# A change to a kernel

A Trainium2 kernel in Tile. Each change is traced through the code before it is run; then its result is given, and at the end why.

## The inputs

The reference program's inputs, by name, type and shape:

~~~text
x: float32 [2708, 256]
adj: int32 [2708, 2708]
L0_gnn_W: float32 [256, 256]
L0_gnn_a: float32 [512]
L0_ffn_Wg: float32 [256, 8]
L0_ffn_bg: float32 [8]
L0_ffn_W1: float32 [8, 256, 1024]
L0_ffn_b1: float32 [8, 1024]
L0_ffn_W2: float32 [8, 1024, 256]
L0_ffn_b2: float32 [8, 256]
L1_gnn_W_gcn: float32 [255, 255]
L1_gnn_W_att: float32 [256, 256]
L1_gnn_a_att: float32 [512, 1]
L1_ffn_gate_w: float32 [256, 16]
L1_ffn_gate_b: float32 [16]
L1_ffn_w1: float32 [16, 256, 512]
L1_ffn_b1: float32 [16, 512]
L1_ffn_w2: float32 [16, 512, 256]
L1_ffn_b2: float32 [16, 256]
L1_ffn_gamma: float32 [256]
L1_ffn_beta: float32 [256]
~~~

## The kernel

This version passes the check below. Parts that the changes do not touch are left out, as marked.

~~~python
import math
from contextlib import ExitStack
import concourse.bass as bass
import concourse.tile as tile
from concourse import mybir
from concourse.masks import make_identity
from concourse._compat import with_exitstack
F32 = mybir.dt.float32
F32R = mybir.dt.float32r
F8 = mybir.dt.float8e4
BF16 = mybir.dt.bfloat16
ET = mybir.EngineType
LANDED = mybir.DependencyInfo(mybir.DependencyClass.Sync, mybir.DependencyReason.DATA)
I32 = mybir.dt.int32
AF = mybir.ActivationFunctionType
OP = mybir.AluOpType
AX = mybir.AxisListType
PSUM = bass.MemoryType.PSUM
DRAM = bass.MemoryType.DRAM
P = 128
LN_EPS = 1e-5
TINY = 2.0 ** -100
MIN_NORM = 1e-15
THETA_EPS = 2.0 ** -23
LEAST = math.acosh(1.0 + THETA_EPS)
LN_TABLE = "natural_log_exp_and_others"
TANH_TABLE = "exp_and_others"
class Turns:
    def __init__(self):
        self.now, self.due = 0, []
    def start(self, piece, after=0):
        self.due.append([self.now + after, piece])
    def step(self):
        for entry in list(self.due):
            if entry[0] <= self.now:
                wait = next(entry[1], None)
                if wait is None:
                    self.due.remove(entry)
                else:
                    entry[0] = self.now + wait
        self.now += 1
    def finish(self):
        while self.due:
            self.now = max(self.now, min(entry[0] for entry in self.due))
            self.step()
@with_exitstack
def kernel_body(
    ctx: ExitStack,
# ... lines 49 to 65 left out
    L1_ffn_b1: bass.AP,
    L1_ffn_w2: bass.AP,
    L1_ffn_b2: bass.AP,
    L1_ffn_gamma: bass.AP,
    L1_ffn_beta: bass.AP,
    out: bass.AP,
):
    nc = tc.nc
    ctx.enter_context(tc.manual_schedule(engines={ET.PE, ET.Activation, ET.DVE, ET.SP}))
    N, D = x.shape
    DC = D // P
    T = -(-N // P)
    TF = N // P
    TAIL = N - TF * P
    assert D == 256 and 0 < TAIL < P and T == TF + 1
# ... lines 81 to 87 stand in the diff
    row = ctx.enter_context(tc.tile_pool(name="row", bufs=2))
    sm = ctx.enter_context(tc.tile_pool(name="scalars", bufs=1))
    dram = ctx.enter_context(tc.tile_pool(name="dram", bufs=1, space=DRAM))
    stage = {}
    def psum_stage(**tags):
        if "scope" in stage:
            stage["scope"].close()
        stage["scope"] = ExitStack()
        stage["n"] = stage.get("n", 0) + 1
        stage["pool"] = stage["scope"].enter_context(
            tc.tile_pool(name=f"psum{stage['n']}", bufs=1, space=PSUM))
        stage["tags"] = tags
    ctx.callback(lambda: stage["scope"].close())
    def ps_tile(name, tag="wide", dtype=F32):
        return stage["pool"].tile([P, 2048 // mybir.dt.size(dtype)], dtype, name=name, tag=tag,
                                  bufs=stage["tags"][tag])
    def row_tile(name, bufs):
        return row.tile([P, D], F32, name=name, tag=name, bufs=bufs)
# ... lines 106 to 112 left out
    def rows_in_chunks(name, src, pool=const, queue=nc.gpsimd):
        tl = pool.tile([P, DC, src.shape[1]], F32, name=name)
        queue.dma_start(tl, src.rearrange("(c p) f -> p c f", p=P))
        return tl
    mask_scope = ctx.enter_context(ExitStack())
    mask_t = mask_scope.enter_context(tc.tile_pool(name="mask", bufs=1)).tile(
        [P, T, W], F8, name="mask_t")
    room_scope = ExitStack()
    rooms = [room_scope.enter_context(tc.tile_pool(name=f"room{k}", bufs=1)).tile(
        [P, 4096], F32, name=f"room{k}") for k in range(2)]
    a0_scope = ExitStack()
    a0_pool = a0_scope.enter_context(tc.tile_pool(name="a0", bufs=1))
    def adj_rows(i):
        return rooms[i % 2][:, :N].bitcast(I32)
    def mask_rows(i):
        return rooms[i % 2][:, N:N + N // 2].bitcast(BF16)
    def load_adj(i, r):
        nc.sync.dma_start(adj_rows(i)[:r], adj[i * P:i * P + r, :])
    x_all = a0_pool.tile([P, T, D], F32, name="x_all")
    LAG = 4
    def load_x(t0, t1):
        nc.sync.dma_start(
            x_all[:, t0:t1, :], x[t0 * P:t1 * P, :].rearrange("(t p) d -> p t d", p=P)
        )
# ... lines 137 to 149 stand in the diff
    load_adj(*tiles[0])
    load_adj(*tiles[1])
    ident = const.tile([P, P], F32, name="ident")
    make_identity(nc, ident)
    def filled(name, value, cols=1, dtype=F32, pool=const):
        tl = pool.tile([P, cols], dtype, name=name)
        nc.gpsimd.memset(tl, value)
        return tl
    def counted(name, pattern, base, step, cols, dtype=F32):
        tl = const.tile([P, cols], dtype, name=name)
        nc.gpsimd.iota(tl, pattern=pattern, base=base, channel_multiplier=step,
                       allow_small_or_imprecise_dtypes=True)
        return tl
    eps, x_total = filled("eps", LN_EPS), filled("x_total", 0.0, D, pool=a0_pool)
    nc.scalar.preload_act_table_set(LN_TABLE)
    w0_t = a0_pool.tile([P, DC, D + 3], F32, name="w0_t")
    for c in range(DC):
        ps = ps_tile("w0_ps")
        for o in range(DC):
            nc.tensor.transpose(
                ps[:, o * P:(o + 1) * P], w0_rows[o][:, c * P:(c + 1) * P], ident
            )
        nc.scalar.copy(w0_t[:, c, :D], ps[:, :D])
    def score_weights():
# ... lines 174 to 180 left out
        for k, (which, coef) in enumerate(((1, 0.2), (1, 0.8), (0, 0.8))):
            nc.scalar.activation(w0_t[:, :, D + k], raw[:, :, which], AF.Copy, scale=coef)
    count = [0]
    def stat(n, dtype=F32):
        count[0] += 1
        small = n <= 24
        return sm.tile([P, 24 if small else 48], dtype, name=f"stat{count[0]}",
                       tag="stat" if small else "stat_w", bufs=44 if small else 8)[:, :n]
    def kept(name, fill=None, cols=T):
        tl = sm.tile([P, cols], F32, name=name)
        if fill is not None:
            nc.gpsimd.memset(tl, fill)
        return tl
    def ts(a, s1, op0, s2=None, op1=None, dtype=F32):
        o = stat(a.shape[1], dtype)
        if op1 is None:
            nc.vector.tensor_scalar(o, a, s1, None, op0=op0)
        else:
            nc.vector.tensor_scalar(o, a, s1, s2, op0=op0, op1=op1)
        return o
    def tt(a, b, op, o=None):
        o = stat(a.shape[1]) if o is None else o
        nc.vector.tensor_tensor(o, a, b, op)
        return o
    def sts(a, s, op0, b, op1, o=None):
        o = stat(a.shape[1]) if o is None else o
        nc.vector.scalar_tensor_tensor(o, a, s, b, op0=op0, op1=op1)
        return o
    def recip(a):
        o = stat(a.shape[1])
        nc.vector.reciprocal(o, a)
        return o
# ... lines 213 to 224 stand in the diff
        down = ts(k, -1.0, OP.mult, 254.0, OP.add, dtype=I32)
        scale = ts(down, 23, OP.logical_shift_left, dtype=I32).bitcast(F32)
        m = tt(tt(u, scale, OP.mult), ts(scale, -1.0, OP.add), OP.add)
        z = tt(m, recip(ts(m, 2.0, OP.add)), OP.mult)
        z2 = tt(z, z, OP.mult)
        terms = [2.0 / (2 * n + 1) for n in range(8)]
        q = ts(z2, terms[7], OP.mult)
        for c in reversed(terms[1:7]):
            q = sts(q, c, OP.add, z2, OP.mult)
        q = sts(q, terms[0], OP.add, z, OP.mult)
        return tt(ts(k, -127.0, OP.add, math.log(2.0), OP.mult), q, OP.add)
    class Norm:
        def __init__(self, name):
            self.mv = kept(f"mv_{name}", 1.0, cols=2 * T).rearrange("p (t k) -> p t k", k=2)
            self.rstd = kept(f"rstd_{name}")
        def stats(self, src, t, r):
            st = row.tile([P, 6], F32, name="bn")
            nc.vector.bn_stats(st[:r], src)
            nc.vector.bn_aggr(self.mv[:r, t, :], st[:r])
        def root(self, group):
            lo, n = group[0][0], len(group)
            o = self.rstd[:, lo:lo + n]
            nc.scalar.activation(o, self.mv[:, lo:lo + n, 1], AF.Ln, bias=eps)
            nc.scalar.activation(o, o, AF.Exp, scale=-0.5)
        def mend(self, group):
            lo, n = group[0][0], len(group)
            o = self.rstd[:, lo:lo + n]
            newton(self.mv[:, lo:lo + n, 1], o, LN_EPS, o)
        def apply(self, dst, src, t, r):
            nc.vector.tensor_scalar(dst, src, self.mv[:r, t, 0:1], self.rstd[:r, t:t + 1],
                                    op0=OP.subtract, op1=OP.mult)
        def shift(self, group):
            lo, n = group[0][0], len(group)
            return sts(self.mv[:, lo:lo + n, 0], -1.0, OP.mult, self.rstd[:, lo:lo + n], OP.mult)
        def apply_s(self, dst, src, t, r, shift):
            nc.scalar.activation(dst, src, AF.Identity, scale=self.rstd[:r, t:t + 1], bias=shift[:r])
    ln_a0 = Norm("a0")
    def turn_rows(src, r, ps=None):
        if ps is None:
            ps = ps_tile("tr_ps")[:, :D].rearrange("p (c n) -> p c n", n=P)
        for c in range(DC):
            nc.tensor.transpose(ps[:, c, :r], src[:, c * P:(c + 1) * P], ident[:r, :r])
# ... lines 267 to 271 left out
    nc.gpsimd.iota(nobody[:, D:D + 1].bitcast(I32), pattern=[[0, 1]], base=N, channel_multiplier=1)
    minus_one, half, ones_f = filled("minus_one", -1.0), filled("half", 0.5), filled("ones_f", 1.0, 32)
    ident_bf = const.tile([P, P], BF16, name="ident_bf")
    nc.gpsimd.tensor_copy(ident_bf, ident)
    nc.gpsimd.memset(mask_t[:, TF, :], 1.0)
    nc.gpsimd.memset(mask_t[:, :TF, N:], 0.0)
    wg0 = rows_in_chunks("wg0", L0_ffn_Wg)
    wg1 = rows_in_chunks("wg1", L1_ffn_gate_w)
    E0, E1 = L0_ffn_Wg.shape[1], L1_ffn_gate_w.shape[1]
    bg0 = broadcast_rows("bg0", L0_ffn_bg, 0, E0)
    bg1 = broadcast_rows("bg1", L1_ffn_gate_b, 0, E1)
    w1x = const.tile([P, DC, 2 * D], F32, name="w1x")
    rank = {E: counted(f"rank{E}", [[-1, E]], E, 0, E) for E in (E0, E1)}
    tri = filled("tri", 1.0, P, BF16)
    nc.gpsimd.affine_select(out=tri, in_=tri, pattern=[[1, P]], compare_op=OP.is_gt,
                            fill=0.0, base=0, channel_multiplier=-1)
    ones_bf = filled("ones_bf", 1.0, P, BF16)
    valid = filled("valid", 1.0, T)
    nc.gpsimd.affine_select(out=valid, in_=valid, pattern=[[-P, T]], compare_op=OP.is_gt,
                            fill=0.0, base=N, channel_multiplier=-1)
# ... lines 292 to 298 left out
    def sums_d(name, zero=False):
        t = dram.tile([N + P, D], F32, name=name)
        if zero:
            nc.sync.dma_start(t[:TF * P, :].rearrange("(t p) d -> p t d", p=P),
                              nobody[:, :D].unsqueeze(1).to_broadcast([P, TF, D]))
            nc.sync.dma_start(t[TF * P:N, :], nobody[:TAIL, :D])
        nc.sync.dma_start(t[N:, :], nobody[:, :D])
        return t
    class Router:
        def __init__(self, layer, E, groups, w_gate, b_gate):
            self.w_gate, self.b_gate, self.E, self.layer = w_gate, b_gate, E, layer
            self.blocks = NB = blocks_of(E)
            self.rows_d = dram.tile([NB * P, RW], F32, name=f"rows_d{layer}")
            self.logits = sm.tile([P, T, E], F32, name=f"logits{layer}")
            nc.gpsimd.memset(self.logits, 0.0)
            self.hot = sm.tile([P, T, 2, E], BF16, name=f"hot{layer}")
            self.place = sm.tile([P, T, 2], I32, name=f"place{layer}")
            self.tail = sm.tile([P, T, 3], F32, name=f"tail{layer}")
            nc.gpsimd.iota(self.tail.bitcast(I32)[:, :, 0], pattern=[[P, T]], base=0,
                           channel_multiplier=1)
            self.room, self.page, self.next = (
                kept(f"{name}{layer}", 0.0, E) for name in ("room", "page", "next"))
# ... lines 321 to 323 left out
        def fill(self, lo=0, hi=None):
            hi = self.blocks if hi is None else min(hi, self.blocks)
            nc.sync.dma_start(self.rows_d[lo * P:hi * P, :].rearrange("(b p) d -> p b d", p=P),
                              nobody.unsqueeze(1).to_broadcast([P, hi - lo, RW]))
        def turn(self, two):
            ps = ps_tile("tr_ps").rearrange("p (t c n) -> p t c n", c=DC, n=P)
            for q, (t, r) in enumerate(two):
                turn_rows(self.rows[t][:r, :D], r, ps[:, q])
            self.xt[two[0][0]] = ps
        def evict(self, two):
            ps = self.xt.pop(two[0][0])
            xt = row.tile([P, 2, DC, P], F32, name="xts", bufs=2)
            if two[1][1] == P:
                nc.scalar.copy(xt, ps)
            else:
                for q, (t, r) in enumerate(two):
                    nc.scalar.copy(xt[:, q, :, :r], ps[:, q, :, :r])
            for q, (t, r) in enumerate(two):
                self.xt[t] = xt[:, q]
        def gate(self, two):
            ps = ps_tile("gate_ps")[:, :2 * self.E].rearrange("p (t e) -> p t e", e=self.E)
            for q, (t, r) in enumerate(two):
                project(ps[:r, q], self.xt.pop(t), self.w_gate, r)
            self.ps[two[0][0]] = ps
        def take(self, two):
            ps = self.ps.pop(two[0][0])
            for q, (t, r) in enumerate(two):
                nc.vector.tensor_tensor(self.logits[:r, t, :], ps[:r, q], self.b_gate[:r], OP.add)
        def scratch(self, n):
            return row_tile("junk", 4)[:, :n * self.E]
        def pick(self, group, k):
            E, lo, n = self.E, group[0][0], len(group)
            hi = lo + n
# ... lines 357 to 359 left out
            seen = self.logits[:, lo:hi]
            if k == 0:
                self.top, first = stat(n), self.tail[:, lo:hi, 1]
                top = self.top
            else:
                rest = tiled(self.scratch(n))
                nc.vector.scalar_tensor_tensor(rest, self.hot[:, lo:hi, 0], -3e38, seen,
                                               op0=OP.mult, op1=OP.add)
                seen, top, first = rest, stat(n), stat(n)
# ... lines 369 to 373 left out
            if group[-1][1] < P:
                nc.vector.tensor_tensor(first, first, valid[:, lo:hi], OP.mult)
            nc.vector.tensor_tensor(self.hot[:, lo:hi, k], order,
                                    first.unsqueeze(2).to_broadcast([P, n, E]), OP.is_equal)
            if k == 1:
                nc.vector.tensor_tensor(self.tail[:, lo:hi, 2], self.top, top, OP.subtract)
# ... lines 380 to 400 left out
        def number(self, group):
# ... lines 402 to 406 left out
            def small(name, dtype=F32):
                return row.tile([P, E], dtype, name=name, tag=f"{name}{E}", bufs=2)
            def wide(a):
                return a.unsqueeze(1).to_broadcast([P, 2 * n, E])
            over, pages, ends = small("over"), small("pages", I32), self.ends[:, g]
            v.tensor_tensor(over, sums, self.room, OP.subtract)
            v.tensor_scalar(pages, over, 0.0, P - 1.0, op0=OP.max, op1=OP.add)
            v.tensor_scalar(pages, pages, 7, 7, op0=OP.logical_shift_right,
                            op1=OP.logical_shift_left)
            v.tensor_tensor_scan(ends, pages, pages, self.ends[:, g - 1, E - 1:] if g else 0.0,
                                 op0=OP.add, op1=OP.bypass)
            jump = small("jump")
            v.tensor_tensor(jump, ends, pages, OP.subtract)
            v.tensor_tensor(jump, jump, self.page, OP.subtract)
# ... lines 421 to 423 left out
            v.tensor_tensor(at, ps, wide(self.next), OP.add)
            v.tensor_tensor(past, past, wide(jump), OP.mult)
            v.tensor_tensor(at, at, past, OP.add)
            v.tensor_tensor(at, at, hot, OP.mult)
            with nc.allow_low_precision(reason="whole numbers below 2 ** 24"):
                v.tensor_reduce(self.place[:, lo:lo + n].rearrange("p t k -> p (t k)"), at, AX.X,
                                OP.add)
            v.copy_predicated(self.page, pages, ends)
            v.tensor_tensor(self.room, pages, over, OP.subtract)
            v.tensor_tensor(self.next, self.page, self.room, OP.subtract)
            for t, r in group:
                for k in range(2):
# ... lines 436 to 439 left out
                    for other in self.moves:
                        tc.declare_no_dep(ins.ins, other, reason="every row has its place")
                    self.moves.append(ins.ins)
                del self.rows[t]
        def whose(self, name):
            NB, E, G = self.blocks, self.E, len(self.groups)
            whole, each = stat(1), stat(1)
            junk = row.tile([P, G * E], F32, name="ended", tag=f"ended{E}", bufs=1)
# ... lines 448 to 453 left out
            mine = sts(whole[:NB], -float(E), OP.mult, each[:NB], OP.add, stat(1)[:NB])
            ps = ps_tile(name)[:, :NB]
            nc.tensor.matmul(ps, mine.to_broadcast([NB, P]), ident[:NB, :NB],
                             start=True, stop=True)
            return ps
    def parts_of(name, b2):
        E = b2.shape[0]
        whole = [a0_pool.tile([P, D], F32, name="xn", bufs=4) for _ in range(2)]
        part = [a0_pool.tile([P, D], F32, name="xt", bufs=3)[:, :P].bitcast(BF16) for _ in range(3)]
# ... lines 463 to 465 left out
        for k in range(3):
            a = whole[k % 2]
            nc.gpsimd.tensor_copy(part[k], a)
            if k < 2:
                nc.gpsimd.tensor_tensor(whole[1 - k % 2], a, part[k], OP.subtract)
        res = const.tile([P, D], BF16, name=name)
        for k in range(3):
            nc.gpsimd.tensor_copy(res[32 * k:32 * k + 32], part[k][32 * k:32 * k + 32])
        return res
    b2_parts = []
    class Experts:
        def __init__(self, layer, router, w1, b1, w2, func, sums, rooms):
            self.layer, self.router, self.w1, self.w2 = layer, router, w1, w2
            self.func, self.sums, self.b1 = func, sums, b1
            _, _, self.F = w1.shape
            self.FC, self.NB = self.F // P, router.blocks
# ... lines 482 to 488 left out
        def table(self, ps, name, pool):
            tl = pool.tile([1, self.NB], I32, name=f"{name}{self.layer}")
# ... lines 491 to 507 left out
        def fetch(self, b):
            xg = self.pool.tile([P, RW], F32, name="xg", bufs=8)
            ins = nc.sync.dma_start(xg, self.router.rows_d[b * P:(b + 1) * P, :])
            for other in self.router.moves:
                tc.add_manual_dep(ins.ins, other.name, LANDED, reason="any group's row")
            self.rows[b] = xg
        def tables(self):
# ... lines 515 to 522 left out
            nc.vector.tensor_scalar(self.mine, ps, -1.0, float(self.router.E), op0=OP.mult,
                                    op1=OP.add)
# ... lines 525 to 534 left out
        def weigh(self, b):
            xg = self.rows[b]
            side, w = (self.pool.tile([P, 1], F32, name=nm, bufs=3) for nm in ("side", "w"))
            nc.vector.tensor_scalar(side, xg[:, D + 1:D + 2], self.mine[:, b:b + 1], -0.5,
                                    op0=OP.is_equal, op1=OP.add)
# ... lines 540 to 552 left out
        def outputs(self, b, ht, w):
# ... lines 554 to 560 left out
            nc.vector.tensor_scalar(w, w, 0.5, 0.5, op0=OP.mult, op1=OP.add)
            yo = self.pool.tile([P, D], F32, name="yo", bufs=4)
            nc.vector.tensor_scalar(yo, ps[:, :D], w, None, op0=OP.mult)
            nc.gpsimd.indirect_dma_start(
                out=self.sums[b % len(self.sums)][:, :], in_=yo, in_offset=None,
                out_offset=bass.IndirectOffsetOnAxis(ap=self.rows.pop(b)[:, D:D + 1].bitcast(I32),
                                                     axis=0), compute_op=OP.add)
        def run(self, pool, aside=lambda: None, beside=lambda b: None):
            self.pool = pool
            self.add_room(pool.tile([P, 2 * DC * self.F], F32, name="room2"))
            self.b1_rows = pool.tile(list(self.b1.shape), F32, name=f"b1_{self.layer}")
# ... lines 572 to 593 left out
    router0 = Router(0, E0, pairs, wg0, bg0)
    ln_f0 = Norm("f0")
    g_all = a0_pool.tile([P, T, D + 3], F32, name="g_all0")
    e_bc = a0_pool.tile([P, W], F32, name="e_bc")
    nc.gpsimd.memset(g_all[:, TF, D:], 0.0)
    nc.gpsimd.memset(g_all[:, TF, D:D + 1], TINY)
    KT = TAIL + 1
    xts, accs, zs, mts = {}, {}, {}, {}
    def front(t, r):
        xn = a0_pool.tile([P, D], F32, name="xn", bufs=4)
        ln_a0.apply(xn[:r], x_all[:r, t, :], t, r)
        nc.gpsimd.tensor_tensor(x_total[:r], x_total[:r], xn[:r], OP.add)
        yield 1
        ps = turn_rows(xn[:r], r)
# ... lines 608 to 611 left out
        ps = ps_tile("h_ps", "acc")
        project(ps[:r, :D + 3], xt, w0_t, r)
        yield 1 if t < TF else 2
        nc.scalar.activation(g_all[:r, t, D:], ps[:r, D:D + 3], AF.Exp)
        nc.scalar.activation(g_all[:r, t, :D], ps[:r, :D], AF.Copy, scale=g_all[:r, t, D:D + 1])
        if t % 2:
            yield 1
            yield from front_spread(pairs[t // 2])
    def front_mean():
        ps = ps_tile("total_ps", "acc")[:, :DC * 32].rearrange("p (c n) -> p c n", n=32)
# ... lines 622 to 627 left out
        mean = ps_tile("mean_ps", "acc")
        project(mean[:32, :D], total, w0_t[:, :, :D], 32)
        yield 1
        nc.scalar.activation(g_all[:32, TF, :D], mean[:32, :D], AF.Copy, scale=TINY / N)
    def front_spread(pair):
        ps = ps_tile("e_ps", "acc")
        for k, (t, r) in enumerate(pair):
            nc.tensor.transpose(ps[:, k * P:k * P + r],
                                g_all[:r, t, D + 2:D + 3].to_broadcast([r, P]), ident[:r, :r])
        yield 1
        lo = pair[0][0] * P
        n = (len(pair) - 1) * P + pair[-1][1]
        nc.vector.tensor_copy(e_bc[:, lo:lo + n], ps[:, :n])
    def mask_turn(i, r, part):
        ps = ps_tile("mt_ps", "mt", BF16).rearrange("p (c n) -> p c n", n=P)
        for k, (c, w) in enumerate(tiles[8 * part:8 * part + 8]):
            nc.tensor.transpose(ps[:w, k, :r], mask_rows(i)[:r, c * P:c * P + w], ident_bf[:r, :r])
        mts[i, part] = ps
    def mask_keep(i, r, part):
        ps, cs = mts.pop((i, part)), tiles[8 * part:8 * part + 8]
        full = sum(w == P for _, w in cs)
        lo = cs[0][0]
        nc.scalar.copy(mask_t[:, lo:lo + full, i * P:i * P + r], ps[:, :full, :r],
                       saturate=False)
        if full < len(cs):
            nc.scalar.copy(mask_t[:TAIL, TF, i * P:i * P + r], ps[:TAIL, full, :r], saturate=False)
    def mask_tile(i, r, first, turn, keep):
        nc.vector.tensor_scalar(mask_rows(i)[:r], adj_rows(i)[:r], 0.0, None, op0=OP.is_gt)
        if i + 2 < T:
            load_adj(*tiles[i + 2])
        yield first
        for part in range(3):
            mask_turn(i, r, part)
            yield keep
            mask_keep(i, r, part)
            yield turn - keep
    def weigh(pair, j):
        k = P if j < TF else KT
        lo, n = pair[0][0] * P, (len(pair) - 1) * P + pair[-1][1]
# ... lines 667 to 670 left out
        nc.vector.scalar_tensor_tensor(z[:k, :n], zr[:k, :n], 1.0, mask_t[:k, j, lo:lo + n],
                                       op0=OP.add, op1=OP.mult)
        zs[pair[0][0], j] = z
    def gather(pair, j):
        k = P if j < TF else KT
        z = zs.pop((pair[0][0], j))
        for q, (i, r) in enumerate(pair):
            if j == 0:
                accs[i] = ps_tile("att_ps", "acc")
            nc.tensor.matmul(accs[i][:r, :D + 1], z[:k, q * P:q * P + r], g_all[:k, j, :D + 1],
                             start=(j == 0), stop=(j == TF))
    def close0(pair, ahead, behind):
        for i, r in pair:
            ps = accs.pop(i)
            ri = row.tile([P, 1], F32, name="rinv")
            nc.vector.reciprocal(ri[:r], ps[:r, D:D + 1])
            nc.vector.scalar_tensor_tensor(x_all[:r, i, :], ps[:r, :D], ri[:r], x_all[:r, i, :],
                                           op0=OP.mult, op1=OP.add)
# ... lines 689 to 695 left out
        for t, r in pair:
            router0.rows[t] = a0_pool.tile([P, RW], F32, name="xr", bufs=6)
            ln_f0.apply(router0.rows[t][:r, :D], x_all[:r, t, :], t, r)
            yield 1
        yield ahead - 1
        router0.turn(pair)
        yield behind
        router0.evict(pair)
        yield ahead
        router0.gate(pair)
        yield behind
        router0.take(pair)
        router0.pick(pair, 0)
        yield 1
        router0.pick(pair, 1)
        yield ahead
        router0.rank(pair)
# ... lines 713 to 729 stand in the diff
    def deviations(group):
        ln_a0.root(group)
        yield 1
# ... lines 733 to 744 stand in the diff
            turns.start(front_mean())
        if step == START:
            sums0 += [sums_d(f"sums0_{k}", zero=k == 1) for k in range(2)]
        if step >= START:
            k, j = divmod(step - START, T)
            weigh(pairs[k], j)
            late.append((pairs[k], j))
            if len(late) > LAG:
                gather(*late.pop(0))
            if j == LAG - 1 and k > 0:
                turns.start(close0(pairs[k - 1], LAG, 3), 3)
            if k + 1 < len(pairs) and j in (0, 11):
                nxt = pairs[k + 1]
                if j // 11 < len(nxt):
                    turns.start(mask_tile(*nxt[j // 11], 4, 4, 3))
# ... lines 760 to 763 left out
        turns.step()
    for last in late:
        gather(*last)
    turns.start(close0(pairs[-1], 0, 0))
    turns.finish()
# ... lines 769 to 780 left out
    def combine_weights(w_gcn, w_gcn_t, att_x, a1_j):
        for c in range(DC):
# ... lines 783 to 787 left out
            for o in range(DC):
                nc.tensor.transpose(ps[:, o * P:(o + 1) * P], w_gcn[:, o, c * P:(c + 1) * P],
                                    ident)
# ... lines 791 to 797 left out
    with tc.tile_pool(name="experts0", bufs=1) as pool:
        l1_weights = load_combined(pool)
        experts0.run(pool, lambda: combine_weights(*l1_weights))
    room_scope.close()
    stage.pop("scope").close()
    acc_scope = ExitStack()
    acc_pool = acc_scope.enter_context(tc.tile_pool(name="psum_acc", bufs=1, space=PSUM))
    def acc_tile():
        return acc_pool.tile([P, 512], F32, name="att_ps", tag="acc", bufs=3)
    psum_stage(tr=2, u=3)
    side = mask_scope.enter_context(tc.tile_pool(name="side", bufs=1))
    h_all = side.tile([P, T, D + 1], F32, name="h_all1")
    nc.gpsimd.memset(h_all[:, TF, :], 0.0)
    att_scope = ExitStack()
    att = att_scope.enter_context(tc.tile_pool(name="att1", bufs=1))
    halves = [att.tile([P, T, D + 2], F32R, name=f"half{k}") for k in range(2)]
# ... lines 814 to 821 stand in the diff
        m = att.tile([P, HALF, P], F32R, name="wide_mask", bufs=4)
        src = mask_t[:, part * HALF:(part + 1) * HALF, i * P:(i + 1) * P]
        if part:
            nc.gpsimd.tensor_copy(m, src)
        else:
            nc.scalar.copy(m, src)
        wide_masks[i, part] = m
    ln_a1 = Norm("a1")
    c0, scale, p_all, p_scale = kept("c0", 1.0), kept("scale"), kept("p_all"), kept("p_scale")
    norms = kept("norms", 1.0, 2 * T).rearrange("p (k t) -> p k t", k=2)
    def fetch_rows(tl, src, group):
        full = [t for t, r in group if r == P]
        if full:
            lo = full[0] * P
            nc.sync.dma_start(tl[:, :len(full)], src[lo:lo + len(full) * P, :].rearrange(
                "(t p) d -> p t d", p=P))
        if len(full) < len(group):
            nc.sync.dma_start(tl[:TAIL, len(full)], src[TF * P:N, :])
    x_d = dram.tile([N, D], F32, name="x_d")
    def keep_rows(src, pair):
# ... lines 842 to 844 left out
        else:
            for q, (t, r) in enumerate(pair):
                nc.sync.dma_start(x_d[t * P:t * P + r, :], src[:r, q])
    def project1(pair):
        xa = h_all[:, pair[0][0]:pair[0][0] + 2, :D]
        xb = side.tile([P, 2, D], F32, name="xp", bufs=4)
        fetch_rows(xa, sums0[0], pair)
        fetch_rows(xb, sums0[1], pair)
        yield 3
        if pair[1][1] == P:
            nc.gpsimd.tensor_tensor(xa, xa, xb, OP.add)
        else:
            for q, (t, r) in enumerate(pair):
                nc.gpsimd.tensor_tensor(xa[:r, q], xa[:r, q], xb[:r, q], OP.add)
        yield 1
        keep_rows(xa, pair)
        for q, (t, r) in enumerate(pair):
# ... lines 862 to 866 left out
        xp = [side.tile([P, RW], F32, name="xr", bufs=14)[:, :D] for _ in pair]
        for q, (t, r) in enumerate(pair):
            ln_a1.apply(xp[q][:r], xa[:r, q], t, r)
        yield 1
        ps = ps_tile("tr_ps", "tr").rearrange("p (t c n) -> p t c n", c=DC, n=P)
        for q, (t, r) in enumerate(pair):
# ... lines 873 to 875 left out
        xt = row.tile([P, 2, DC, P], F32, name="xts", bufs=2)
        if pair[1][1] == P:
            nc.scalar.copy(xt, ps)
        else:
            for q, (t, r) in enumerate(pair):
                nc.scalar.copy(xt[:, q, :, :r], ps[:, q, :, :r])
        for q, (t, r) in enumerate(pair):
            nc.scalar.activation(row_tile("junk", 4)[:r, 1:], xp[q][:r, 1:], AF.Square,
                                 accum_out=norms[:r, 0, t:t + 1])
        yield 1
        us = []
        for q, (t, r) in enumerate(pair):
            us.append(ps_tile("u_ps", "u"))
            project(us[q][:r], xt[:, q], w1x, r)
        yield 1
        for q, (t, r) in enumerate(pair):
# ... lines 892 to 897 stand in the diff
        v = stat(3 * n)
        sts(d, 2.0, OP.add, d, OP.mult, v[:, :n])
        nc.vector.tensor_scalar(v[:, n:].rearrange("p (k t) -> p k t", k=2), norms[:, :, lo:hi],
                                MIN_NORM * MIN_NORM, None, op0=OP.max)
        y = stat(3 * n)
        nc.scalar.activation(y, v, AF.Ln)
        nc.scalar.activation(y, y, AF.Exp, scale=-0.5)
        yield 1
        y = newton(v, y)
        u = tt(tt(v[:, :n], y[:, :n], OP.mult), d, OP.add)
        f = tt(log1p(u), y[:, n:2 * n], OP.mult)
        wx = tt(tt(v[:, 2 * n:], y[:, 2 * n:], OP.mult), f, OP.mult)
        part = sts(wx, LEAST, OP.max, recip(ts(wx, MIN_NORM, OP.max)), OP.mult)
        tt(part, f, OP.mult, scale[:, lo:hi])
        score = tt(scale[:, lo:hi], h_all[:, lo:hi, D], OP.mult)
        nc.scalar.activation(p_all[:, lo:hi], score, AF.Exp)
        yield 1
        tt(p_all[:, lo:hi], scale[:, lo:hi], OP.mult, p_scale[:, lo:hi])
# ... lines 916 to 927 stand in the diff
                                       halves[0][:r, t, :D].bitcast(F32),
                                       op0=OP.mult, op1=OP.subtract)
    def split_h(lo, hi):
        for t, r in tiles[lo:hi]:
            split(t, r, h_all[:r, t, :D], p_scale[:r, t:t + 1])
    def sum_up(i, j):
        k = P if j < TF else KT
        if i not in accs:
            accs[i] = acc_tile()
        for half_k in halves:
            nc.tensor.matmul(accs[i][:, :D + 2], wide_masks[i, j // HALF][:k, j % HALF, :],
                             half_k[:k, j, :], start=(j == 0 and half_k is halves[0]),
                             stop=(j == TF and half_k is halves[1]))
    def add_h(mean, lo, hi):
        for t, r in tiles[lo:hi]:
            nc.tensor.matmul(mean[:32, :D], scale[:r, t:t + 1].to_broadcast([r, 32]),
                             h_all[:r, t, :D], start=t == 0, stop=t == TF)
# ... lines 945 to 951 stand in the diff
        turns.step()
        if k in (12, 14):
# ... lines 954 to 994 stand in the diff
        nc.scalar.activation(th[:r], lo[:r], AF.Tanh, scale=-0.5)
        nc.scalar.activation(ex[:r], lo[:r], AF.Exp, scale=-1.0)
        yield 1
        nc.vector.scalar_tensor_tensor(lo[:r], ex[:r], 1.0, th[:r], op0=OP.add, op1=OP.mult)
        nc.vector.scalar_tensor_tensor(emb[:r, t, :], ps[:r, :D], ri[:r], lo[:r],
# ... lines 1000 to 1008 stand in the diff
        xq = []
        for k in range(0, n, 2):
            xp = side.tile([P, 2, D], F32, name="xp", bufs=4)
            fetch_rows(xp, x_d, group[k:k + 2])
            xq += [xp[:, 0], xp[:, 1]]
        sq = emb_sq[:, lo:hi]
        v = stat(2 * n)
        nc.vector.tensor_scalar(v[:, :n], sq, MIN_NORM * MIN_NORM, None, op0=OP.max)
        nc.vector.tensor_scalar(v[:, n:], sq, 1.0, None, op0=OP.add)
# ... lines 1018 to 1026 stand in the diff
            nc.scalar.activation(emb[:r, t, 1:], emb[:r, t, 1:], AF.Tanh, scale=inward[:r, q:q + 1])
            nc.scalar.activation(row_tile("junk", 4)[:r, 1:], emb[:r, t, 1:], AF.Square, scale=0.5,
                                 bias=half[:r], accum_out=sig_sq[:r, t:t + 1])
            yield 1
        yield 1
        y = rsqrt(sig_sq[:, lo:hi])
        s_n, e = tt(sig_sq[:, lo:hi], y, OP.mult), stat(n)
        nc.scalar.activation(e, s_n, AF.Exp)
# ... lines 1035 to 1051 stand in the diff
            router1.rows[t] = side.tile([P, RW], F32, name="xr", bufs=14)
# ... lines 1053 to 1061 stand in the diff
        yield 8
        router1.rank(group)
        yield 3
        router1.number(group)
    def logits1(two):
        router1.turn(two)
        yield 2
        router1.evict(two)
        yield 2
        router1.gate(two)
        yield 2
        router1.take(two)
    for i in range(2, T):
        for part in range(4):
            for j in range(T * part // 4, T * (part + 1) // 4):
# ... lines 1077 to 1083 stand in the diff
                widen(i + 1, 1)
            turns.step()
        turns.start(finish1(*tiles[i]))
    att_scope.close()
    rooms1 = [ctx.enter_context(tc.tile_pool(name=f"room1_{k}", bufs=1)).tile(
        [P, 2048], F32, name=f"room1_{k}") for k in range(2)]
    experts1 = Experts(1, router1, L1_ffn_w1, L1_ffn_b1, L1_ffn_w2, AF.Relu, sums1, rooms1)
    experts1.load_first(sm)
    turns.finish()
    stage.pop("scope").close()
    acc_scope.close()
    psum_stage(wide=5, acc=3)
    gamma_beta = ctx.enter_context(tc.tile_pool(name="gamma_beta", bufs=1))
    gamma = broadcast_rows("gamma", L1_ffn_gamma, 0, D, pool=gamma_beta)
    beta = broadcast_rows("beta", L1_ffn_beta, 0, D, pool=gamma_beta)
    def add_beta(b):
        if 4 <= b < 4 + T:
            t, r = tiles[b - 4]
            nc.gpsimd.tensor_tensor(x1[:r, t, :], x1[:r, t, :], beta[:r], OP.add)
# ... lines 1103 to 1118 stand in the diff
        ln_y.root(chunk)
        yield 1
# ... lines 1121 to 1131 stand in the diff
    for chunk in chunks:
        turns.start(last1(chunk))
        turns.step()
    turns.finish()
_INS = [
    "x", "adj", "L0_gnn_W", "L0_gnn_a", "L0_ffn_Wg", "L0_ffn_bg", "L0_ffn_W1", "L0_ffn_b1",
    "L0_ffn_W2", "L0_ffn_b2", "L1_gnn_W_gcn", "L1_gnn_W_att", "L1_gnn_a_att", "L1_ffn_gate_w",
    "L1_ffn_gate_b", "L1_ffn_w1", "L1_ffn_b1", "L1_ffn_w2", "L1_ffn_b2", "L1_ffn_gamma",
    "L1_ffn_beta",
]
def kernel(**inputs):
    import numpy as _np
    import concourse.bacc as _bacc
    import concourse.tile as _tile
    from concourse import mybir as _mybir
    from concourse.bass_utils import run_bass_kernel_spmd as _run
    nc = _bacc.Bacc("TRN2", target_bir_lowering=False, num_devices=1)
    arrays, args = {}, []
    for name in _INS:
        a = _np.ascontiguousarray(_np.asarray(inputs[name]))
        arrays[f"in_{name}_dram"] = a
        args.append(nc.dram_tensor(f"in_{name}_dram", a.shape, _mybir.dt.from_np(a.dtype),
                                   kind="ExternalInput").ap())
    args.append(nc.dram_tensor("out_0_dram", inputs["x"].shape, _mybir.dt.float32,
# ... lines 1156 to 1160 left out
~~~

## The check

Each version is built for the chip and then run in the instruction-level simulator with its race detector on. The run must end, and the outputs must be finite and agree with the reference within bounds. A version can fail by a data race, a semaphore race, a deadlock, NaN or inf, wrong values, a read of memory that it has not written, or a refusal by the build. The simulator fills memory that was never written with NaN and refuses most reads of bytes that still belong to an earlier tile. Tile gives a tile its slot at its first write; tiles of one tag take their slots in the order in which the code first writes them, while other ready work may be reordered; a deadlock over slots is found when the kernel is built.

## Change 1, to the kernel above

~~~diff
--- before.py
+++ after.py
@@ -81,7 +81,8 @@
     tiles = [(t, P if t < TF else TAIL) for t in range(T)]
     pairs = [tiles[k:k + 2] for k in range(0, T, 2)]
     chunks = [tiles[k:k + 4] for k in range(0, T, 4)]
-    octets = [tiles[0:8], tiles[8:16], tiles[16:20], tiles[20:]]
+    firsts = [tiles[0:2], tiles[2:4]] + chunks[1:]
+    sixes = [tiles[k:k + 6] for k in range(0, T, 6)]
     W = T * P
     RW = D + 3
     const = ctx.enter_context(tc.tile_pool(name="const", bufs=1))
@@ -137,13 +138,14 @@
     def z_tile(name):
         return a0_pool.tile([P, 2 * P], F32, name=name, tag="z", bufs=LAG + 3)
     w0_rows, a0 = [z_tile("w0_rows") for _ in range(DC)], [z_tile("a0") for _ in range(2)]
+    load_x(0, 2)
     for o in range(DC):
         nc.sync.dma_start(w0_rows[o], L0_gnn_W[o * P:(o + 1) * P, :])
-    load_x(0, 2)
+    load_x(2, 4)
     for k in range(2):
         nc.sync.dma_start(a0[k], bass.AP(tensor=L0_gnn_a.tensor, offset=L0_gnn_a.offset + k * D,
                                          ap=[[0, P], [1, D]]))
-    load_x(2, 6)
+    load_x(4, 6)
     load_x(6, 12)
     load_x(12, TF)
     nc.sync.dma_start(x_all[:TAIL, TF, :], x[TF * P:N, :])
@@ -213,12 +215,12 @@
     def newton(v, y, plus=0.0, o=None):
         h = sts(sts(v, plus, OP.add, y, OP.mult), -0.5, OP.mult, y, OP.mult)
         return sts(h, 1.5, OP.add, y, OP.mult, o)
-    def rsqrt(v):
+    def rsqrt(v, o=None):
         shifted = ts(v.bitcast(I32), 1, OP.logical_shift_right, dtype=I32)
         y = ts(shifted, -1.0, OP.mult, float(0x5F3759DF), OP.add, dtype=I32).bitcast(F32)
-        for _ in range(3):
+        for _ in range(2):
             y = newton(v, y)
-        return y
+        return newton(v, y, o=o)
     def log1p(u):
         t = ts(u, 1.0, OP.add)
         k = ts(t.bitcast(I32), 23, OP.logical_shift_right, dtype=I32)
@@ -713,17 +715,17 @@
         yield behind
         router0.number(pair)
     turns = Turns()
-    for k in range(0, router0.blocks, 10):
-        router0.fill(k, k + 10)
     sums0 = []
     experts0 = Experts(0, router0, L0_ffn_W1, L0_ffn_b1, L0_ffn_W2, AF.Gelu, sums0, rooms)
     def mask_first(k):
         yield from mask_tile(*tiles[k], 1, 2, 1)
-    turns.start(mask_first(0), 8)
-    turns.start(mask_first(1), 14)
+    fills = {0: 2, 11: 1, 16: 2}
+    filled_to = 0
+    turns.start(mask_first(0), 10)
+    turns.start(mask_first(1), 15)
     late, read = [], 0
     def read_tile():
-        group = next(g for g in chunks if g[0][0] <= read <= g[-1][0])
+        group = next(g for g in firsts if g[0][0] <= read <= g[-1][0])
         ln_a0.stats(x_all[:group[read - group[0][0]][1], read, :], *group[read - group[0][0]])
         if read == group[-1][0]:
             turns.start(deviations(group))
@@ -733,12 +735,15 @@
         ln_a0.mend(group)
     START = T - 1
     for step in range(START + T * len(pairs)):
-        while read < min(T, 4 + 2 * step):
+        for _ in range(fills.get(step, 0)):
+            router0.fill(filled_to, filled_to + 10)
+            filled_to += 10
+        while read < min(T, 2 + 2 * step):
             read_tile()
             read += 1
         if step == 0:
+            turns.step()
             score_weights()
-            turns.step()
         if step < T:
             turns.start(front(*tiles[step]))
         if step == T:
@@ -814,8 +819,6 @@
     zeros = filled("zeros", 0.0, T, pool=att)
     tiny = filled("tiny", TINY, pool=att)
     nc.scalar.preload_act_table_set(LN_TABLE)
-    for half_k in halves:
-        nc.vector.tensor_copy(half_k[:, :, D + 1], zeros)
     HALF = T // 2
     wide_masks = {}
     def widen(i, part):
@@ -892,6 +895,8 @@
             nc.scalar.activation(row_tile("junk", 4)[:r, 1:], us[q][:r, :D - 1], AF.Square,
                                  accum_out=norms[:r, 1, t:t + 1])
             nc.scalar.copy(h_all[:r, t, :], us[q][:r, D - 1:])
+    def minus(v):
+        nc.vector.tensor_scalar(v[..., 1:], v[..., :1].bitcast(F32), -1.0, None, op0=OP.mult)
     def factors1(lo, n):
         hi = lo + n
         d = ts(c0[:, lo:hi], -1.0, OP.add, THETA_EPS, OP.max)
@@ -916,12 +921,17 @@
         nc.vector.tensor_copy(halves[0][:, lo:hi, D], p_all[:, lo:hi])
         nc.vector.tensor_tensor(halves[1][:, lo:hi, D], p_all[:, lo:hi],
                                 halves[0][:, lo:hi, D].bitcast(F32), OP.subtract)
+        for half_k in halves:
+            minus(half_k[:, lo:hi, D:])
         if hi == T:
-            nc.vector.tensor_copy(halves[0][:32, TF, D:D + 1], tiny[:32, :1])
-            nc.vector.tensor_copy(halves[1][:32, TF, D:D + 1], zeros[:32, :1])
-            nc.vector.tensor_copy(halves[0][:TAIL, TF, D:D + 1], p_all[:TAIL, TF:T])
-            nc.vector.tensor_tensor(halves[1][:TAIL, TF, D:D + 1], p_all[:TAIL, TF:T],
-                                    halves[0][:TAIL, TF, D:D + 1].bitcast(F32), OP.subtract)
+            last = [half_k[:, TF, D:] for half_k in halves]
+            nc.vector.tensor_copy(last[0][:32, :1], tiny[:32, :1])
+            nc.vector.tensor_copy(last[1][:32, :1], zeros[:32, :1])
+            nc.vector.tensor_copy(last[0][:TAIL, :1], p_all[:TAIL, TF:T])
+            nc.vector.tensor_tensor(last[1][:TAIL, :1], p_all[:TAIL, TF:T],
+                                    last[0][:TAIL, :1].bitcast(F32), OP.subtract)
+            for half in last:
+                minus(half[:32])
     def split(t, r, src, by):
         nc.scalar.activation(halves[0][:r, t, :D], src, AF.Copy, scale=by)
         nc.vector.scalar_tensor_tensor(halves[1][:r, t, :D], src, by,
@@ -945,7 +955,7 @@
     turns = Turns()
     widen(0, 1)
     widen(1, 1)
-    FIRST = 16
+    FIRST = 12
     for k in range(len(pairs) + 11):
         if k < len(pairs):
             turns.start(project1(pairs[k]))
@@ -954,41 +964,40 @@
             widen(k // 2 - 6, 0)
         if k == FIRST // 2 + 10:
             turns.start(factors1(0, FIRST))
-    split_h(0, 8)
+        if k >= FIRST // 2 + 13:
+            lo = 4 * (k - FIRST // 2 - 13)
+            split_h(lo, lo + 4)
+    split_h(lo + 4, FIRST)
     turns.start(factors1(FIRST, T - FIRST))
-    turns.step()
-    turns.step()
-    split_h(8, FIRST)
     turns.finish()
     psum_stage(wide=5)
     mean = ps_tile("mean_ps")
     for j in range(FIRST):
         for i in range(2):
             sum_up(i, j)
-        if j == 8:
-            add_h(mean, 0, FIRST)
-    split_h(FIRST, TF)
-    for t in range(FIRST, TF):
-        for i in range(2):
-            sum_up(i, t)
-    add_h(mean, FIRST, T)
+    add_h(mean, 0, T)
+    split_h(FIRST, FIRST + 4)
+    widen(2, 0)
+    split_h(FIRST + 4, TF)
     nc.scalar.preload_act_table_set(TANH_TABLE)
     split(TF, 32, mean[:32, :D], TINY / N)
     split(TF, TAIL, h_all[:TAIL, TF, :D], p_scale[:TAIL, TF:T])
-    widen(2, 0)
+    for t in range(FIRST, T):
+        for i in range(2):
+            sum_up(i, t)
     widen(2, 1)
     emb = h_all[:, :, :D]
     emb_sq, sig_sq = kept("emb_sq", 1.0), kept("sig_sq", 32.0)
-    router1 = Router(1, E1, octets, wg1, bg1)
+    router1 = Router(1, E1, sixes, wg1, bg1)
     router1.fill()
     sums1 = [sums_d(f"sums1_{k}", zero=k == 1) for k in range(2)]
     x1 = emb
     ln_f1, ln_y = Norm("f1"), Norm("y")
     def finish1(t, r):
         ps = accs.pop(t)
-        ri, ni = (row.tile([P, 1], F32, name=nm) for nm in ("rinv", "ninv"))
-        nc.vector.reciprocal(ri[:r], ps[:r, D:D + 1])
-        nc.vector.tensor_scalar(ni[:r], ri[:r], -1.0, None, op0=OP.mult)
+        inv = row.tile([P, 2], F32, name="inv")
+        nc.vector.reciprocal(inv[:r], ps[:r, D:D + 2])
+        ri, ni = inv[:, :1], inv[:, 1:]
         lo, ex = (side.tile([P, D], F32, name=nm, bufs=2) for nm in ("lo", "ex"))
         th = row_tile("junk", 4)
         nc.scalar.activation(lo[:r], ps[:r, :D], AF.Relu, scale=ni[:r])
@@ -1000,9 +1009,20 @@
                                        op0=OP.mult, op1=OP.max)
         yield 1
         nc.scalar.activation(ex[:r, 1:], emb[:r, t, 1:], AF.Square, accum_out=emb_sq[:r, t:t + 1])
-        group = next((g for g in octets if g[-1][0] == t), None)
+        group = next((g for g in sixes if g[-1][0] == t), None)
         if group is not None:
             turns.start(points1(group), 1)
+    def log_of(w):
+        bits = ts(w.bitcast(I32), 2.0 ** -23 * math.log(2.0), OP.mult,
+                  -(127 - 0.043) * math.log(2.0), OP.add)
+        for _ in range(2):
+            e = stat(w.shape[1])
+            nc.scalar.activation(e, bits, AF.Exp)
+            yield 2
+            part = tt(tt(w, e, OP.subtract), recip(tt(w, e, OP.add)), OP.mult)
+            bits = sts(part, 2.0, OP.mult, bits, OP.add)
+            yield 1
+        return bits
     def points1(group):
         lo, n = group[0][0], len(group)
         hi = lo + n
@@ -1018,9 +1038,9 @@
         y = rsqrt(v)
         yield 1
         roots = tt(v, y, OP.mult)
-        u = tt(tt(sq, recip(ts(roots[:, n:], 1.0, OP.add)), OP.mult), roots[:, :n], OP.add)
-        yield 1
-        inward = sts(log1p(u), LEAST, OP.max, y[:, :n], OP.mult)
+        u = tt(roots[:, :n], roots[:, n:], OP.add)
+        yield 1
+        inward = sts((yield from log_of(u)), LEAST, OP.max, y[:, :n], OP.mult)
         inward = ts(inward, 0.5, OP.mult)
         yield 1
         for q, (t, r) in enumerate(group):
@@ -1035,17 +1055,20 @@
         yield 1
         ie = recip(e)
         out_half = sts(tt(e, ie, OP.subtract), 0.25, OP.mult, y, OP.mult)
-        cosh2 = tt(e, ie, OP.add)
+        cosh = ts(tt(e, ie, OP.add), 0.5, OP.mult)
         for q, (t, r) in enumerate(group):
             by = out_half[:r, q:q + 1]
-            nc.vector.tensor_scalar(emb[:r, t, 1:], emb[:r, t, 1:], by, by, op0=OP.mult, op1=OP.add)
-            nc.vector.tensor_tensor(x1[:r, t, 1:], xq[q][:r, 1:], emb[:r, t, 1:], OP.add)
-            nc.vector.scalar_tensor_tensor(x1[:r, t, 0:1], cosh2[:r, q:q + 1], 0.5, xq[q][:r, 0:1],
-                                           op0=OP.mult, op1=OP.add)
+            nc.gpsimd.tensor_scalar(xq[q][:r, 1:], xq[q][:r, 1:], by, None, op0=OP.add)
+            nc.gpsimd.tensor_scalar(x1[:r, t, 0:1], xq[q][:r, 0:1], cosh[:r, q:q + 1], None,
+                                    op0=OP.add)
+        yield 2
+        for q, (t, r) in enumerate(group):
+            nc.vector.scalar_tensor_tensor(x1[:r, t, 1:], emb[:r, t, 1:], out_half[:r, q:q + 1],
+                                           xq[q][:r, 1:], op0=OP.mult, op1=OP.add)
             ln_f1.stats(x1[:r, t, :], t, r)
             yield 1
         dev = ln_f1.rstd[:, lo:hi]
-        nc.vector.tensor_copy(dev, rsqrt(ts(ln_f1.mv[:, lo:hi, 1], LN_EPS, OP.add)))
+        rsqrt(ts(ln_f1.mv[:, lo:hi, 1], LN_EPS, OP.add), dev)
         shift = ln_f1.shift(group)
         yield 1
         for q, (t, r) in enumerate(group):
@@ -1053,9 +1076,9 @@
             ln_f1.apply_s(router1.rows[t][:r, :D], x1[:r, t, :], t, r, shift[:, q:q + 1])
             nc.sync.dma_start(sums1[0][t * P:t * P + r, :], router1.rows[t][:r, :D])
             if q % 2:
-                turns.start(logits1(group[q - 1:q + 1]), 3)
+                turns.start(logits1(group[q - 1:q + 1]), 4)
                 yield 1
-        yield 10
+        yield 11
         router1.pick(group, 0)
         yield 1
         router1.pick(group, 1)
@@ -1077,7 +1100,6 @@
                 sum_up(i, j)
             if i == 2 and part == 0:
                 for old in range(2):
-                    sum_up(old, TF)
                     turns.start(finish1(*tiles[old]), old)
             if part == 0 and i + 1 < T:
                 widen(i + 1, 0)
@@ -1103,16 +1125,17 @@
     with tc.tile_pool(name="experts1", bufs=1) as pool:
         experts1.run(pool, beside=add_beta)
     psum_stage(wide=8)
-    final = ctx.enter_context(tc.tile_pool(name="final", bufs=1))
+    y_all = mask_t.rearrange("p t w -> p (t w)").bitcast(F32)[:, :2 * T * D].rearrange(
+        "p (k t d) -> p k t d", k=2, d=D)
+    for chunk in chunks:
+        lo = chunk[0][0]
+        for k in range(2):
+            fetch_rows(y_all[:, k, lo:lo + len(chunk)], sums1[k], chunk)
     def last1(chunk):
-        n = len(chunk)
-        ya, yb = (final.tile([P, 4, D], F32, name=nm, bufs=3) for nm in ("ya", "yb"))
-        fetch_rows(ya, sums1[0], chunk)
-        fetch_rows(yb, sums1[1], chunk)
         ys = [ps_tile("y_ps")[:, :D] for _ in chunk]
         for q, (t, r) in enumerate(chunk):
-            for k, part in enumerate((ya, yb)):
-                nc.tensor.matmul(ys[q][:r], ident[:r, :r], part[:r, q], start=k == 0, stop=k == 1)
+            for k in range(2):
+                nc.tensor.matmul(ys[q][:r], ident[:r, :r], y_all[:r, k, t], start=k == 0, stop=k == 1)
         yield 1
         for q, (t, r) in enumerate(chunk):
             ln_y.stats(ys[q][:r], t, r)
@@ -1121,11 +1144,12 @@
         ln_y.mend(chunk)
         shift = ln_y.shift(chunk)
         for q, (t, r) in enumerate(chunk):
-            ln_y.apply_s(ya[:r, q], ys[q][:r], t, r, shift[:, q:q + 1])
-            nc.gpsimd.tensor_tensor(ya[:r, q], ya[:r, q], gamma[:r], OP.mult)
+            y = y_all[:r, 0, t]
+            ln_y.apply_s(y, ys[q][:r], t, r, shift[:, q:q + 1])
+            nc.gpsimd.tensor_tensor(y, y, gamma[:r], OP.mult)
         yield 1
         for q, (t, r) in enumerate(chunk):
-            nc.vector.tensor_tensor(x1[:r, t, :], x1[:r, t, :], ya[:r, q], OP.add)
+            nc.vector.tensor_tensor(x1[:r, t, :], x1[:r, t, :], y_all[:r, 0, t], OP.add)
             nc.sync.dma_start(out[t * P:t * P + r, :], x1[:r, t, :])
     nc.scalar.preload_act_table_set(LN_TABLE)
     turns = Turns()
~~~

### Trace

1. Hunks in order.
 - `octets` goes; `firsts` (two pairs, then chunks) and `sixes` arrive.
 - `load_x` pieces are reordered on SP.
 - `rsqrt` gains `o`.
 - `router0.fill` moves into the step loop through `fills`; mask starts become 10 and 15; tiles are read two per step; `score_weights` follows the first `turns.step()`.
 - Column `D + 1` of `halves` changes from zeros to minus column `D`.
 - `FIRST` 16 → 12; splits move into the loop; `sum_up` order changes; the two `sum_up(old, TF)` calls go.
 - `router1` uses `sixes`; `finish1` uses one reciprocal of two columns.
 - `log_of` replaces `log1p` in `points1`; Pool takes part of the x1 sum; delays become 4 and 11.
 - `y_all` aliases `mask_t`; pool `final` goes.

2. Sizes. Three parts of 8 tiles give T ≤ 24; `tiles[20:]` was a used group, so T > 20; `pair[1]` and two `HALF` parts require T even. `rooms` hold N + N/2 in 4096 words, so N ≤ 2730 and T = 22, TF = 21, TAIL ≤ 42. The tail code writes 32 rows first, and `KT = TAIL + 1` must lie in them; the passing kernel read KT rows whose `:D` come only from those 32-row writes, so TAIL ≤ 31 holds. pairs: 11; HALF = 11; START = 21.

3. First layer norms. Step 0 reads tiles 0,1 and starts `deviations(firsts[0])`; the explicit step runs `root`, the closing step runs `mend` and then `front(0)`, which stands later in `due`. Step 1 reads 2,3 and runs `root`; step 2 mends before `front(2)`. Chunk 4..7 completes at step 3, is mended at step 4 before `front(4)`; chunk 20,21 completes at step 10. Every `apply` follows its `mend`. `x_all` pieces 0:2, 2:4, 4:6 still cover everything.

4. Is mask tile 1 ready for `weigh(pairs[0], 0)` at step 21? Step s closes with now = s + 1. Tile 1 starts at 15, turns at 16, 18, 20, keeps at 17, 19, 21; now 21 is the end of step 20. It is in time. Tile 0 keeps last at 16 and stands before tile 1 in `due`, so its `mt` tile is read before the next one is written.

5. Fills. Counts are 2 + 1 + 2 = 5, covering blocks 0..49. Earlier the loop ran over `range(0, router0.blocks, 10)`, so exactness needs 41 to 50 blocks. `blocks_of` is left out. At least 2·2689/128, about 42, blocks are needed, so the fifth call is not empty; with 8 experts the bound is about 50. More blocks than that would leave rows unfilled; this stays a residual risk. All fills precede step 21, long before the first `number`, and `nobody` is written earlier in the code.

6. `rsqrt`: two Newton rounds plus `newton(v, y, o=o)` make three, and only the last `sts` writes `o`. `dev` therefore receives the result directly.

7. `factors1(0, 12)`. `project1` for pair 5 starts at k = 5; factors start after the step of k = 16, offset 11, equal to pair 7 with k = 18 earlier. Segments run at k = 17, 18, 19. Does `split_h(0, 4)` see `p_scale`? It is traced after the step of k = 19, where segment three writes it. k = 20, 21 give lo = 4, 8; the last `split_h(12, 12)` is empty. The second call has n = 10, so 30 columns go to `stat_w`: v, y and three Newton tiles, 5 of 8 slots; the first call's five have had their last use at k = 18.

8. `minus`. The output is F32R and the input an F32 view of an already rounded value; DVE's `tensor_scalar` allows it in SBUF. Columns 0..11 and 12..21 of `D + 1` are written on all partitions from `D`, copied from `p_all`. For TF the 32 rows get TINY or 0, then p, then `minus(half[:32])`, so row TAIL is covered. Local name `half` does not touch the outer 0.5 tile, because `factors1` is its own function. Thus column `D + 1` of the sum is exactly the negative of column `D`, and `ni = inv[:, 1:]` is -1/sum. Both are nonzero. `inv` has two slots, as `rinv` had, with the same lifetime.

9. Sums for i = 0, 1. j = 0..11, then t = 12..21 with TF last, so start and stop flags are met once and the removed TF calls are replaced. `add_h(mean, 0, T)` starts at t = 0 and stops at TF; `scale` for 12..21 was written before `turns.finish()` returned. Could `widen(2, 0)` hang for a slot? `wide_mask` has 4 slots, held by (0,0), (1,0), (0,1), (1,1). The first two are last used at j = 10, already traced, and those matmuls need only splits 0..11, earlier on Activation. (2,0) and (2,1) take them; (3,0) takes one that the TF sum frees, also traced earlier.

10. `log_of`. The bit estimate of ln w is off by at most about 0.03; each pass adds 2(w − e)/(w + e), with an exact e leaving about 2/3·z³, near 2e-6 and then rounding. New u = s + sqrt(1 + s²), so ln u equals the old log1p of u − 1. For small s cancellation costs about 1e-7 absolute, against a floor LEAST near 4.9e-4: a relative 2e-4 at worst. Exp belongs to the loaded `exp_and_others` set, as the Trainium skill's ScalarE page lists.

11. x1. Pool adds `by` to `xq[1:]` and writes column 0 from `xq` column 0 plus cosh; DVE then adds `emb * out_half`. This is algebraically the old result. All operands are in SBUF, which Pool may use, and the dependencies are Tile's.

12. Slots of `xp` (4, three per group). A group holds them from its fetch until its DVE sum, about 20 to 27 turns; groups start 24 turns apart, the last 16. Group 3's two fetches meet three held tiles. Do they close a cycle? The SP fetch waits for group 2's DVE sums. Those need Activation, DVE and Pool work on data already fetched; group 2's own SP stores come only after its sums, and group 1's stores were issued about nine turns earlier. Nothing ahead of the release needs SP past that fetch. It costs time only.

13. Other `router1` state. The last `logits1` starts at t + 4 and takes at t + 10; `pick` comes at t + 1 + 11 = t + 12. `xr` has 14 slots against at most 6 + 6 rows. Groups start at even tiles, so pairs stay whole. Group 3 is shorter by about 5 turns and still reaches `pick` and `number` about 11 turns after group 2, so `self.top` and the chained `ends` keep order. There are four groups, as before.

14. `y_all`. `mask_t` has 22·2816 = 61,952 bytes; 2·22·256·4 = 45,056 fit. `mask_scope` stays open. The last `widen` read precedes the fetches in the code, and it is the same tile, so Tile orders the write after it. The tail fetch writes TAIL rows and only `:r` is read. `y_all[:r, 0, t]` is overwritten by `apply_s` after the matmuls that read it. PSUM lifetimes have unchanged yields.

15. Weighing. No fault follows from printed lines. The remaining doubts are the block count in step 5 and the ellipsis slicing of an access pattern in `minus`, on which the Trainium skill does not say. The riskiest new access is `split_h` inside the loop, closed by segment three running in the step of k = 19. The forecast is a pass.

Verdict before the run: it passes the check (chance of passing: 77 in 100).

### Result

The version passed the check. It also gave the right result on a Trainium2 chip.

## Why change 1 passed

A near version read memory that it had not written, or went out of bounds:

~~~text
RuntimeError: Attempt to read data for sbuf tensor p_scale_7685 (id: 1183) accessed memory that's uninitialized
~~~

From that version to this one:

~~~diff
--- before.py
+++ after.py
@@ -965,6 +965,6 @@
         if k == FIRST // 2 + 10:
             turns.start(factors1(0, FIRST))
-        if k >= FIRST // 2 + 12:
-            lo = 4 * (k - FIRST // 2 - 12)
+        if k >= FIRST // 2 + 13:
+            lo = 4 * (k - FIRST // 2 - 13)
             split_h(lo, lo + 4)
     split_h(lo + 4, FIRST)
~~~

The tightest place is the first read of `p_scale` by a split inside the `project1` loop. `turns.step()` stands before `turns.start(factors1(0, FIRST))` in each trip. With `FIRST = 12` the start falls after the step of k = 16. `factors1` writes `p_scale` only after its second `yield 1`, in `tt(p_all[:, lo:hi], scale[:, lo:hi], OP.mult, p_scale[:, lo:hi])`. Its three pieces therefore run at k = 17, 18 and 19.

`if k >= FIRST // 2 + 13:` first holds at k = 19, after that step, with lo = 0. Trips 20 and 21 split from 4 and 8, and the closing `split_h(lo + 4, FIRST)` is empty.

The near version used `FIRST // 2 + 12`. Its first split came at k = 18, when only the second piece had run, so tiles 0 to 3 were read from an unwritten `p_scale`. The message names that tensor. Its last trip would also have split tiles 12 to 15, before the second `factors1` was started.

The rule is that for most reads, the `scale` operand here included, a tile's bytes must be written by code traced earlier than the read; here the simulator reports the read of NaN-filled, never-written memory. It comes from the check's text and the message. Which of those splits was met first is not printed; the one at k = 18 is likely.

The trace in hindsight. The forecast was right. Step 7 decided it: it placed the third piece of `factors1` at k = 19, and step 15 named that read as the riskiest.

Step 12 miscounts twice. "about 20 to 27 turns": with six tiles the printed yields put the sums at 19 to 24 turns after the fetch, so the slots come free at about 20, 22 and 24. "about nine turns earlier": group 1's stores fall 26 to 28 turns after its start and group 3 starts 40 after it, so 12 to 14. Its conclusion stands.

Step 5 rested on the unprinted block count and step 7 on an unprinted part of `project1`. The pass settles, for the checked inputs, the fill count and the slicing in `minus`; the chip run gave right results as well.

To carry over. When work is moved into a loop that steps generators, count the trip in which the producing piece runs, including whether the start stands after that trip's step, and compare it with the consumer's first trip.
